# A change to a kernel

A Trainium2 kernel in raw Bass. Each change is traced through the code before it is run; then its result is given, and at the end why.

## The inputs

The reference program's inputs, by name, type and shape:

~~~text
x: float32 [8, 512, 512]
ctx_1024: float32 [8, 120, 512]
mask_Bx1xSxS2_ik1: int32 [8, 1, 512, 120]
L0_xattn_wq: float32 [512, 512]
L0_xattn_bq: float32 [512]
L0_xattn_wk: float32 [512, 512]
L0_xattn_bk: float32 [512]
L0_xattn_wv: float32 [512, 512]
L0_xattn_bv: float32 [512]
L0_xattn_wo: float32 [512, 512]
L0_xattn_bo: float32 [512]
L0_ffn_w1: float32 [2048, 512]
L0_ffn_b1: float32 [2048]
L0_ffn_w2: float32 [512, 2048]
L0_ffn_b2: float32 [512]
~~~

## The kernel

This version passes the check below. Parts that the changes do not touch are left out, as marked.

~~~python
from contextlib import ExitStack
import concourse.bass as bass
from concourse import mybir
ALU = mybir.AluOpType
ACT = mybir.ActivationFunctionType
F32 = mybir.dt.float32
F32R = mybir.dt.float32r
BF16 = mybir.dt.bfloat16
I32 = mybir.dt.int32
U8 = mybir.dt.uint8
AX_X = mybir.AxisListType.X
P = 128
# ... lines 13 to 20 left out
def xattn_bitffn_kernel(nc, x, ctx_in, mask, wq, bq, wk, bk, wv, bv, wo, bo, w1, b1, w2, b2, out):
    NB, S, D = x.shape
    S2 = ctx_in.shape[1]
    F = w1.shape[0]
    HD = 32
    HG = P // HD
    G = D // P
    T = S // P
    KD = D // P
    KF = F // P
    U = G * T
    CH = 512
    FC = F // CH
    GK = HG * S2
    SCALE = float(HD) ** -0.5
    assert S == CH and D == CH and GK <= CH and T == G and FC == 4 and KF == 16 and NB > 2
# ... lines 37 to 42 left out
    QR = 6
    TURNS, PROJ, MASK_AT, HIDE_AT, X_AT, CTX_AT, STATS_AT, LN1_AT = {}, {2: ("v", 0, 0)}, {}, {}, {}, {}, {}, {}
    for b in range(1, NB):
# ... lines 46 to 54 left out
        for u, (kind, k) in turns.items():
            TURNS[base + u] = (kind, b, k)
        for u, (kind, g) in proj.items():
            PROJ[base + u] = (kind, b, g)
# ... lines 59 to 80 left out
    YT = [("c", 0, 0), ("x", 0, 0), ("x", 0, 1), ("x", 0, 2), ("x", 0, 3), ("k", 0, 0)]
    FIRST = len(YT)
    AJ = [("k", 0, 0)] + [("q", 0, g) for g in range(G)]
    Y = [("x", 0, 0), ("k", 0, 0)]
    for n in range(NU):
# ... lines 86 to 95 left out
        if n in TURNS:
            YT.append(TURNS[n])
            Y.append(TURNS[n])
# ... lines 99 to 103 left out
    YT_N = {use: i for i, use in enumerate(YT)}
    AJ_N = {use: i for i, use in enumerate(AJ)}
    Y_N = {use: i for i, use in enumerate(Y)}
    YT_ACT = {use: i for i, use in enumerate(use for use in YT if use[0] != "k")}
    AJ_ACT = {use: i for i, use in enumerate(use for use in AJ if use[0] in ("q", "k", "o"))}
    with ExitStack() as stack:
        def sb(name, shape, dt=F32):
            return stack.enter_context(nc.sbuf_tensor(name, shape, dt))
        def psum(name, shape, dt=F32):
            return stack.enter_context(nc.psum_tensor(name, shape, dt))
        def sem(name):
            return stack.enter_context(nc.semaphore(name))
        ident = sb("ident", [P, P])
        neg_half = sb("neg_half", [P, T])
        masked_c = sb("masked_c", [P, 1])
        bq_col = sb("bq_col", [P, G])
        bk_col = sb("bk_col", [P, G])
        bv_row = sb("bv_row", [S2, D])
        bo_row = sb("bo_row", [P, D])
        b1_row = sb("b1_row", [P, F])
        b2_row = sb("b2_row", [P, D])
        wq_h = sb("wq_h", [P, KD, D], F32R)
# ... lines 126 to 132 stand in the diff
        w_abs = sb("w_abs", [P, 2, 4])
        w_mean = sb("w_mean", [P, 2])
        w_inv = sb("w_inv", [P, 2])
        w_deq = sb("w_deq", [P, 2])
        xn = sb("xn", [P, T, D])
        xnT_h = sb("xnT_h", [P, KD, S], F32R)
        xnT_l = sb("xnT_l", [P, KD, S], F32R)
        ctx_k = sb("ctx_k", [P, D])
# ... lines 141 to 154 stand in the diff
        bn1 = sb("bn1", [P, T, 6])
        mv1 = sb("mv1", [P, T, 2])
        ln1 = sb("ln1", [P, 3, T])
        x2 = sb("x2", [P, XR, D])
        yw = sb("yw", [P, 2, D])
        bn2 = sb("bn2", [P, T, 6])
        mv2 = sb("mv2", [P, T, 2])
        yq = sb("yq", [P, 6, T])
        y_deq = sb("y_deq", [P, 8])
        q_x = sb("q_x", [P, 2, D], BF16)
        q_xT = sb("q_xT", [P, 3, KD, P], BF16)
        hid = sb("hid", [P, 2, F])
        hs = sb("hs", [P, 7, T])
        h_deq = sb("h_deq", [P, T])
        q_h = sb("q_h", [P, F], BF16)
        q_hT = sb("q_hT", [P, 2, KF, P], BF16)
        ones = q_xT[:, 0, 0:2].rearrange("p k q -> p (k q)").bitcast(F32)
        mask0_in = yw[:].rearrange("p a d -> p (a d)").bitcast(I32)[:, 0:T * S2].rearrange("p (t c) -> p t c", t=T)
        stage = x2[:, 0:T].rearrange("p t d -> p (t d)")
        q_h_tail = xn[:, 0:2].rearrange("p t d -> p (t d)").bitcast(BF16)
        sq_tail = xn[:, 2:4].rearrange("p t d -> p (t d)").bitcast(BF16)
        ps_s = [psum(f"ps_s{i}", [P, CH]) for i in range(HG)]
        ps_t = psum("ps_t", [P, CH])
# ... lines 178 to 188 stand in the diff
        names += [f"piece{p}_in" for p in range(8)] + [f"first{t}_in" for t in range(T)]
        names += [f"res{i}_in" for i in range(XR)] + [f"out{i}" for i in range(XR)]
        names += [f"qxT{i}_in" for i in range(3)] + [f"qhT{i}_in" for i in range(2)]
        s = {n: sem(n) for n in names}
        def wait(eng, name, count):
            if count > 0:
                eng.wait_ge(s[name], count)
        x_v = x.rearrange("b (t p) d -> b p t d", p=P)
        xt_v = x.rearrange("b (t p) d -> b t p d", p=P)
        mask_v = mask.rearrange("b o (t p) k -> (b o) p t k", p=P)
        out_v = out.rearrange("b (t p) d -> b t p d", p=P)
        w1_v = w1.rearrange("(j c p) d -> j p c d", p=P, c=KF // 4)
# ... lines 201 to 206 stand in the diff
        Z0 = NU - UP0
        def y_bank(k):
            return ps_t if k >= NT - 4 and k % 2 == 0 else ps_y
        def rounded(k):
            return q_h_tail if k >= NT - 4 and k % 2 else q_h[:]
        def z_bank(j):
            return (ps_z, ps_s[0], ps_s[1])[(j - Z0) % 3] if j > Z0 else ps_z
        def turn_bank(use):
            i = YT_N[use]
            return (ps_t, ps_y, ps_z, ps_s[1], ps_s[2], ps_y)[i] if i < FIRST else ps_y
        def q_bank(a, g):
            return (ps_a, ps_s[3], ps_s[1], ps_s[2])[g] if a == 0 else ps_a
        def k_bank(a):
            return ps_t if a == 0 else ps_a
        def ready(p):
            if p in ROUND_DVE:
                return "w_ready_dve", ROUND_DVE.index(p) + 1
            return "w_ready_pool", ROUND_POOL.index(p) + 1
        block = stack.enter_context(nc.Block())
        @block.sync
        def _(sp):
            def load_piece(p):
                m, j = divmod(p, 4)
                if m == 0:
                    dst, src = piece_buf[p].rearrange("p (c d) -> p c d", d=D), w1_v[j]
                else:
                    dst, src = piece_buf[p], w2_v[j]
                sp.dma_start(dst, src).then_inc(s[f"piece{p}_in"], 16)
            def load_residual(k):
                b, t = divmod(k, T)
                if k == 2:
                    sp.wait_ge(s["wT_full"], 4 * (TURN.index(5) + 1))
                wait(sp, f"out{x2_at(k)}", 16 * (k // XR))
                sp.dma_start(x2[:, x2_at(k)], xt_v[b, t]).then_inc(s[f"res{x2_at(k)}_in"], 16)
            def turn_x(k):
                wait(sp, "qx_ready", k + 1)
                wait(sp, "z_full", FC * (k - 2))
                sp.dma_start_transpose(q_xT[:, k % 3], q_x[:, k % 2]).then_inc(s[f"qxT{k % 3}_in"], 16)
            def turn_h(k):
                if k == NT - 1:
                    sp.wait_ge(s["qh_last"], 1)
                else:
                    wait(sp, "qh_ready", k + 1)
                wait(sp, "y_full", k - 1)
                sp.dma_start_transpose(q_hT[:, k % 2], rounded(k)).then_inc(s[f"qhT{k % 2}_in"], 16)
            def store(k):
                b, t = divmod(k, T)
                wait(sp, "y_evac", k + 1)
                sp.dma_start(out_v[b, t], x2[:, x2_at(k)]).then_inc(s[f"out{x2_at(k)}"], 16)
            def slot(n):
                if n == 2:
                    sp.wait_ge(s["wT_full"], 4)
                    load_piece(6)
                if n == 3:
                    sp.wait_ge(s["wT_full"], 8)
                    load_piece(7)
                if n == 4:
                    sp.wait_ge(s["wo_split"], 1)
# ... lines 265 to 272 left out
                if k is not None:
                    load_residual(k)
                k = tile_at(n, QH0)
                if k is not None:
                    turn_h(k)
                if n in MASK_AT:
                    b = MASK_AT[n]
                    wait(sp, "turn_full", YT_N[("k", b, 0)] + 1)
                    sp.dma_start(mask_in, mask_v[b]).then_inc(s["mask_in"], 16)
                if n in X_AT:
                    b = X_AT[n]
                    wait(sp, "turn_full", YT_N[("x", b - 1, 3)] + 1)
                    sp.dma_start(xn[:], x_v[b]).then_inc(s["x_in"], 16)
                if n in CTX_AT:
                    b = CTX_AT[n]
                    wait(sp, "hidden_ready", b)
                    sp.dma_start(ctx_s, ctx_in[b]).then_inc(s["ctx_in"], 16)
            for t in range(T):
                sp.dma_start(xn[:, t], xt_v[0, t]).then_inc(s[f"first{t}_in"], 16)
# ... lines 292 to 298 stand in the diff
            sp.dma_start(wv_s[:], wv.rearrange("(k p) n -> p k n", p=P)).then_inc(s["wv_in"], 16)
            wait(sp, "turn_full", YT_N[("x", 0, 3)] + 1)
            sp.dma_start(xn[:], x_v[1]).then_inc(s["x_in"], 16)
            wait(sp, "turn_full", YT_N[("k", 0, 0)] + 1)
            sp.dma_start(ctx_s, ctx_in[1]).then_inc(s["ctx_in"], 16)
            sp.wait_ge(s["wq_split"], 1)
# ... lines 305 to 310 stand in the diff
                             ).then_inc(s["bias_in"], 16)
            for n in range(NU):
                slot(n)
            turn_x(29)
            store(26)
            turn_x(30)
            turn_h(28)
            turn_x(31)
            store(27)
            turn_h(29)
            turn_h(30)
            store(28)
            turn_h(31)
            for k in range(29, NT):
                store(k)
            for i in range(XR):
                wait(sp, f"out{i}", 16 * len(range((i - 4) % XR, NT, XR)))
        @block.tensor
        def _(pe):
            def wait_free(use):
                kind, a, k = use
                if kind == "x":
                    wait(pe, "xT_low", KD * a + k + 1)
# ... lines 334 to 340 stand in the diff
                    wait(pe, "y_evac", a + 1)
            def turn_free(use):
                if YT_N[use] >= FIRST or use[0] == "k":
                    wait_free(Y[Y_N[use] - 1])
                return turn_bank(use)
            def a_bank(use):
                i = AJ_N[use]
                if i >= 1:
                    kind, a, g = AJ[i - 1]
                    if kind == "w":
                        wait(pe, "x2_ready", a + 1)
                    elif kind == "o":
                        wait(pe, "oT_low", a + 1)
                    elif kind == "v":
                        wait(pe, "v_ready", a + 1)
                    else:
                        wait(pe, "a_evac", AJ_ACT[AJ[i - 1]] + 1)
                return ps_a
            def product3(bank, k, kinds):
                for i, (w, m) in enumerate(kinds):
                    last = nc.tensor.matmul(bank, w, m, start=(k == 0 and i == 0), stop=(k == KD - 1 and i == 2))
                return last
            def turn_xn(a, k):
                bank = turn_free(("x", a, k))
                wait(pe, "xn_ready", T * (a + 1))
                for t in range(T):
                    last = nc.tensor.transpose(bank[:, t * P:(t + 1) * P], xn[:, t, k * P:(k + 1) * P], ident[:])
                last.then_inc(s["turn_full"], 1)
            def turn_ctx(a):
                bank = turn_free(("c", a, 0))
                wait(pe, "ctx_in", 16 * (a + 1))
                for k in range(KD):
                    last = nc.tensor.transpose(bank[:, k * S2:(k + 1) * S2], ctx_s[:, k * P:(k + 1) * P],
                                               ident[0:S2, 0:S2])
                last.then_inc(s["turn_full"], 1)
            def turn_keys(a):
                bank = turn_free(("k", a, 0))
                wait(pe, "a_evac", AJ_ACT[("k", a, 0)] + 1)
                for g in range(G):
                    last = nc.tensor.transpose(bank[:, g * S2:(g + 1) * S2], ctx_s[:, g * P:(g + 1) * P],
                                               ident[0:S2, 0:S2])
# ... lines 382 to 390 stand in the diff
                if g == 0:
                    wait(pe, "xT_low", KD * (a + 1))
                for k in range(KD):
                    wh, wl = wq_h[:, k, g * P:(g + 1) * P], wq_l[:, k, g * P:(g + 1) * P]
                    last = product3(bank[:], k, ((wh, xnT_h[:, k]), (wh, xnT_l[:, k]), (wl, xnT_h[:, k])))
                last.then_inc(s["a_full"], 1)
            def scores(k):
                a = k // T
                wait(pe, "keyT_ready", a + 1)
                if k % T == 0:
                    wait(pe, "a_evac", AJ_ACT[("q", a, G - 1)] + 1)
                wait(pe, "exp_done", G * k)
                for g in range(G):
                    for i in range(HG):
                        rows = slice(i * HD, (i + 1) * HD)
                        last = nc.tensor.matmul(ps_s[i][:, g * S2:(g + 1) * S2], qT[rows, k % QR, g],
                                                keyT[rows, a % 2, g], start=True, stop=True)
                last.then_inc(s["sc_full"], 1)
            def turn_probs(n):
                if n == 0:
                    wait(pe, "a_evac", AJ_ACT[("k", 0, 0)] + 1)
                wait(pe, "p_evac", n)
                wait(pe, "prob_ready", n + 1)
                for g in range(G):
                    last = nc.tensor.transpose(ps_t[0:S2, g * P:(g + 1) * P], prob[:, n % 3, g * S2:(g + 1) * S2],
                                               ident[:])
                last.then_inc(s["p_full"], 1)
            def attend(k):
                a = k // T
                bank = a_bank(("o", k, 0))
                wait(pe, "v_ready", a + 1)
                wait(pe, "p_evac", G * k + HG)
                for g in range(G):
                    for i in range(HG):
                        h = g * HG + i
                        last = nc.tensor.matmul(bank[i * HD:(i + 1) * HD, g * P:(g + 1) * P],
                                                v_s[:, a % 2, h * HD:(h + 1) * HD], probT[0:S2, i, g],
                                                start=True, stop=True)
                last.then_inc(s["a_full"], 1)
            def project_out(k):
                bank = a_bank(("w", k, 0))
# ... lines 432 to 438 stand in the diff
                j = FC * k + c
                if j == 0:
                    pe.wait_ge(s["wT_act"], 16)
                    pe.wait_ge(s["wT_dve"], 8)
                if j <= Z0:
                    wait(pe, "z_evac", j)
                else:
                    wait(pe, "z_evac", j - 2)
                    if j <= Z0 + 2:
                        pe.wait_ge(s["exp_done"], NU)
                if c == 0:
                    wait(pe, f"qxT{k % 3}_in", 16 * (k // 3 + 1))
                bank = z_bank(j)
                for i in range(KD):
                    last = nc.tensor.matmul(bank[:], q_xT[:, k % 3, i], w1T[:, i, c * CH:(c + 1) * CH],
                                            start=(i == 0), stop=(i == KD - 1))
                last.then_inc(s["z_full"], 1)
            def ffn_down(k, half):
                if half == 0:
# ... lines 458 to 461 left out
                    else:
                        wait(pe, "p_evac", NU)
                        wait(pe, "y_evac", k - 1)
                    wait(pe, f"qhT{k % 2}_in", 16 * (k // 2 + 1))
                for f in range(8 * half, 8 * half + 8):
                    last = nc.tensor.matmul(y_bank(k)[:], q_hT[:, k % 2, f], w2T[:, f], start=(f == 0), stop=(f == KF - 1))
                if half == 1:
                    last.then_inc(s["y_full"], 1)
            def total_weights(m):
                pe.wait_ge(s["abs_act"], 2 * (m + 1))
                pe.wait_ge(s["abs_dve"], 2 * (m + 1))
                wait(pe, "xT_low", 2)
                wait(pe, "wT_act", 8 * m)
                nc.tensor.matmul(ps_z[:, 0:4], ones, w_abs[:, m], start=True, stop=True).then_inc(s["w_sum"], 1)
            def turn_piece(j, quarters):
                p = TURN[j]
                wait(pe, *ready(p))
                for q in quarters:
                    if q % 2 == 0:
                        wait(pe, "wT_act", 2 * j + q // 2)
                        bank = ps_z
                    else:
                        wait_free(Y[Y_N[("m", j, q)] - 1])
                        bank = ps_y
                    for c in range(4):
                        col = c * D + q * P if p < 4 else (4 * q + c) * P
                        last = nc.tensor.transpose(bank[:, c * P:(c + 1) * P], piece_buf[p][:, col:col + P], ident[:])
                    last.then_inc(s["wT_full"], 1)
            def slot(n):
                if n >= LAG:
                    turn_probs(n - LAG)
                k = tile_at(n, ATT0)
                if k is not None:
                    attend(k)
                if n == TOTAL_AT:
                    total_weights(1)
                if n in TURN_AT:
                    turn_piece(TURN_AT.index(n), (0, 1))
                if n >= UP0:
                    ffn_up((n - UP0) // FC, (n - UP0) % FC)
                if n % G == 0:
                    scores(n // G)
                if n in PROJ:
# ... lines 505 to 514 stand in the diff
                if n in TURN_AT:
                    turn_piece(TURN_AT.index(n), (2, 3))
                if n in TURNS:
                    kind, b, k = TURNS[n]
                    if kind == "x":
                        turn_xn(b, k)
                    elif kind == "c":
                        turn_ctx(b)
                    else:
                        turn_keys(b)
                for half in range(2):
                    k = tile_at(n, DOWN0 + half)
                    if k is not None:
                        ffn_down(k, half)
            def keep_busy(times):
                for _ in range(times):
                    nc.tensor.transpose(ps_s[0][:, 0:P], ident[:], ident[:])
            def first_q(w, m, i):
                for k in range(KD):
                    last = nc.tensor.matmul(ps_a[:], w[:, k, 0:P], m[:, k], start=(i == 0 and k == 0),
                                            stop=(i == 2 and k == KD - 1))
                return last
            pe.wait_ge(s["consts_pool"], 2)
            keep_busy(40)
            turn_ctx(0)
            keep_busy(12)
            for k in range(KD):
                turn_xn(0, k)
            pe.wait_ge(s["wq_high"], 1)
            wait(pe, "turn_evac", YT_ACT[("x", 0, 3)] + 1)
            first_q(wq_h, xnT_h, 0)
# ... lines 546 to 552 stand in the diff
            for g in range(1, G):
                project_q(0, g)
            total_weights(0)
            for n in range(NU):
                slot(n)
            turn_probs(NU - 3)
            ffn_up(28, 2)
            ffn_up(28, 3)
            project_out(30)
            turn_probs(NU - 2)
            ffn_up(29, 0)
            turn_probs(NU - 1)
            ffn_down(27, 0)
            attend(31)
            ffn_up(29, 1)
            project_out(31)
            ffn_up(29, 2)
            ffn_up(29, 3)
            ffn_down(27, 1)
            for c in range(FC):
                ffn_up(30, c)
            for c in range(FC):
                ffn_up(31, c)
            for k in range(28, NT):
                for half in range(2):
                    ffn_down(k, half)
        @block.scalar
        def _(act):
            def evac_turn(use):
                kind, a, k = use
                wait(act, "turn_full", YT_N[use] + 1)
                bank = turn_bank(use)
# ... lines 585 to 592 stand in the diff
                    wait(act, "a_full", AJ_N[("o", k - 1, 0)] + 1)
                wait(act, "p_full", n + 1)
                nc.scalar.copy(probT[0:S2, i], ps_t[0:S2, :].rearrange("p (g q) -> p g q", g=G)
                               ).then_inc(s["p_evac"], 1)
            def evac_q(a, g):
                wait(act, "a_full", AJ_N[("q", a, g)] + 1)
                first = T * a % QR
                whole = min(T, QR - first)
                last = nc.scalar.activation(qT[:, first:first + whole, g],
                                            q_bank(a, g)[:, 0:whole * P].rearrange("p (t q) -> p t q", q=P),
                                            ACT.Identity, bias=bq_col[:, g:g + 1], scale=SCALE)
                if whole < T:
                    last = nc.scalar.activation(qT[:, 0:T - whole, g],
                                                ps_a[:, whole * P:CH].rearrange("p (t q) -> p t q", q=P),
                                                ACT.Identity, bias=bq_col[:, g:g + 1], scale=SCALE)
# ... lines 608 to 614 stand in the diff
            def exps(n):
                wait(act, "sc_max", n + 1)
                wait(act, "p_full", n - 2)
                for g in range(G):
                    last = nc.scalar.activation(prob[:, n % 3, g * S2:(g + 1) * S2],
                                                ps_s[n % HG][:, g * S2:(g + 1) * S2], ACT.Exp,
                                                bias=nmax[:, n % 4, g:g + 1], accum_out=psums[:, n % 4, g:g + 1])
                last.then_inc(s["exp_done"], 1)
            def gelu(k):
                wait(act, "z_evac", FC * (k + 1))
                nc.scalar.activation(hid[:, k % 2], hid[:, k % 2], ACT.Gelu).then_inc(s["gelu_done"], 1)
            def square_h(k):
                wait(act, "gelu_done", k + 1)
                if k >= NT - 4:
                    wait(act, "sq_done", k)
                elif k > 0:
                    wait(act, f"qhT{(k - 1) % 2}_in", 16 * ((k - 1) // 2 + 1))
                nc.scalar.activation(sq_tail if k >= NT - 4 else q_h[:], hid[:, k % 2], ACT.Square, accum_out=hs[:, 0, k % T:k % T + 1]
                                     ).then_inc(s["sq_done"], 1)
# ... lines 634 to 648 left out
            def slot(n):
                if n - 1 in TURN_AT:
                    evac_piece(TURN_AT.index(n - 1), 2)
                if n - 1 in PROJ and PROJ[n - 1][0] == "k" and n % G != 3:
                    evac_keys(PROJ[n - 1][1])
                if n - 1 in PROJ and PROJ[n - 1][0] == "q" and n % G != 3:
                    evac_q(*PROJ[n - 1][1:])
                if n - 1 in TURNS and TURNS[n - 1][0] != "k":
                    evac_turn(TURNS[n - 1])
# ... lines 658 to 666 left out
                if n == 3:
                    act.wait_ge(s["wo_in"], 16)
                    nc.scalar.copy(wo_h[:], stage.rearrange("p (k n) -> p k n", k=KD)).then_inc(s["wo_high"], 1)
                if n in PROJ and PROJ[n][0] == "k" and n % G == 2:
                    evac_keys(PROJ[n][1])
                if n in PROJ and PROJ[n][0] == "q" and n % G == 2:
# ... lines 673 to 685 left out
            for k in range(KD):
# ... lines 687 to 693 left out
            evac_q(0, 2)
            evac_q(0, 3)
            for n in range(NU):
                slot(n)
            exps(NU - 1)
            evac_probs(NU - 3)
            evac_probs(NU - 2)
            gelu(28)
            evac_probs(NU - 1)
            evac_o(31)
            square_h(28)
            for k in range(29, NT):
                gelu(k)
                square_h(k)
        @block.vector
        def _(dve):
            v = nc.vector
            def xT_low(a, k):
# ... lines 712 to 721 stand in the diff
                wait(dve, "a_full", AJ_N[("v", a, 0)] + 1)
                v.tensor_tensor(v_s[:, a % 2], ps_a[0:S2, :], bv_row[:], ALU.add).then_inc(s["v_ready"], 1)
            def add_bk(a):
                wait(dve, "turn_full", YT_N[("k", a, 0)] + 1)
                v.tensor_tensor(keyT[:, a % 2],
                                turn_bank(("k", a, 0))[:, 0:G * S2].rearrange("p (g c) -> p g c", g=G),
                                bk_col[:].unsqueeze(2).to_broadcast([P, G, S2]), ALU.add
                                ).then_inc(s["keyT_ready"], 1)
            def ln1_stats(a, t):
                if a == 0:
                    dve.wait_ge(s[f"first{t}_in"], 16)
                else:
                    wait(dve, "x_in", 16 * a)
                v.bn_stats(out=bn1[:, t], in_=xn[:, t]).then_inc(s["ln1_part"], 1)
                wait(dve, "ln1_part", T * a + t + 1)
                v.bn_aggr(out=mv1[:, t], in_=bn1[:, t]).then_inc(s["ln1_stats"], 1)
            def hide(a, src):
                wait(dve, "mask_in", 16 * (a + 1))
                v.tensor_scalar(hidden_key[:, a % 2], src, 0.0, None, ALU.is_equal).then_inc(s["hidden_ready"], 1)
            def softmax_max(n):
                k, i = divmod(n, G)
                sc = ps_s[i][:, 0:GK].rearrange("p (g c) -> p g c", g=G)
# ... lines 744 to 746 left out
                v.copy_predicated(sc, hidden_key[:, k // T % 2, k % T].unsqueeze(1).to_broadcast([P, G, S2]),
                                  masked_c[:].unsqueeze(2).to_broadcast([P, G, S2])).then_inc(s["sc_masked"], 1)
# ... lines 749 to 754 left out
            def residual(k):
                wait(dve, "xres_ready", k + 1)
                wait(dve, "a_full", AJ_N[("w", k, 0)] + 1)
                v.tensor_tensor(x2[:, x2_at(k)], ps_a[:], x2[:, x2_at(k)], ALU.add).then_inc(s["x2_ready"], 1)
# ... lines 759 to 764 left out
            def ln2_scales(k):
# ... lines 766 to 768 left out
                v.tensor_scalar(yw[:, k % 2], x2[:, x2_at(k)], mv2[:, t, 0:1], None, ALU.subtract
# ... lines 770 to 811 left out
            def weight_scales(m):
# ... lines 813 to 816 left out
                v.tensor_scalar(w_mean[:, m:m + 1], w_mean[:, m:m + 1], 1.0 / (D * F), QUANT_FLOOR, ALU.mult, ALU.max
# ... lines 818 to 837 left out
            def evac_piece(j, q):
                m, r = divmod(TURN[j], 4)
                dve.wait_ge(s["wT_full"], 4 * j + q + 1)
                if m == 0:
                    dst, src = w1T[:, q, r * CH:(r + 1) * CH], ps_y[:]
                else:
                    dst = w2T[:, 4 * q:4 * q + 4, r * P:(r + 1) * P]
                    src = ps_y[:].rearrange("p (c d) -> p c d", c=4)
                v.tensor_scalar(dst, src, -MAGIC, None, ALU.add).then_inc(s["wT_dve"], 1)
            def slot(n):
                k = tile_at(n, RES0)
                if k is not None:
                    residual(k)
                if n > 1:
                    invert_sums(n - 2)
                k = tile_at(n, LOW0)
                if k is not None and (n in PROJ or n not in TURNS):
                    oT_low(k)
                k = tile_at(n, YOUT0)
                if k is not None:
                    evac_down(k)
                k = tile_at(n, LOW0)
                if k is not None and n not in PROJ and n in TURNS:
                    oT_low(k)
                if n - 1 in TURN_AT:
                    evac_piece(TURN_AT.index(n - 1), 3)
                if n - 1 in PROJ and PROJ[n - 1][0] == "v":
                    add_bv(PROJ[n - 1][1])
                if n - 1 in TURNS and TURNS[n - 1][0] == "k":
# ... lines 867 to 872 stand in the diff
                    weight_scales(1)
                if n >= UP0:
                    evac_up((n - UP0) // FC, (n - UP0) % FC)
                if n in TURN_AT:
                    evac_piece(TURN_AT.index(n), 1)
                if n % G == 0:
                    softmax_max(n)
                if n in ROUND_DVE_AT:
                    round_piece(ROUND_DVE_AT[n])
                if n == 3:
                    dve.wait_ge(s["wo_high"], 1)
                    v.tensor_tensor(wo_l[:], stage.rearrange("p (k n) -> p k n", k=KD), wo_h[:].bitcast(F32),
                                    ALU.subtract).then_inc(s["wo_split"], 1)
                if n in SUM_DVE_AT:
                    sum_abs(SUM_DVE_AT[n])
                k = tile_at(n, ABS0)
                if k is not None:
                    h_scale(k)
                k = tile_at(n, LN20)
# ... lines 892 to 896 left out
                if n in HIDE_AT:
                    hide(HIDE_AT[n], mask_in)
                if n in STATS_AT:
                    b, tiles = STATS_AT[n]
                    for t in tiles:
                        ln1_stats(b, t)
            v.memset(masked_c[:], MASKED_SCORE).then_inc(s["consts_dve"], 1)
            for t in range(T):
                ln1_stats(0, t)
            for half in range(2):
                dve.wait_ge(s["ln1_math"], 3 * half + 3)
                for t in (2 * half, 2 * half + 1):
                    v.tensor_scalar(xn[:, t], xn[:, t], ln1[:, 2, t:t + 1], ln1[:, 1, t:t + 1], ALU.add, ALU.mult
                                    ).then_inc(s["xn_ready"], 1)
            dve.wait_ge(s["bias_col_in"], 32)
            v.tensor_scalar(bq_col[:], bq_col[:], SCALE, None, ALU.mult).then_inc(s["bias_ready"], 1)
            for k in range(KD):
                xT_low(0, k)
            dve.wait_ge(s["wq_high"], 1)
# ... lines 916 to 921 stand in the diff
            weight_scales(0)
            for n in range(NU):
                if n == UP0:
                    dve.wait_ge(s["bias_in"], 48)
                slot(n)
            evac_down(26)
            oT_low(30)
            invert_sums(NU - 2)
            evac_up(28, 2)
            evac_up(28, 3)
            invert_sums(NU - 1)
            residual(30)
            evac_up(29, 0)
            ln2_stats(30)
            ln2_scales(30)
            oT_low(31)
            evac_up(29, 1)
            h_scale(28)
# ... lines 940 to 959 left out
        def _(pool):
            gp = nc.gpsimd
            def ln1_factors(a, lo, hi, done):
                wait(pool, "ln1_stats", T * a + hi)
                gp.tensor_scalar(ln1[:, 0, lo:hi], mv1[:, lo:hi, 1], LN_EPS, 1.0, ALU.add, ALU.mult
                                 ).then_inc(s["ln1_math"], 1)
                wait(pool, "ln1_math", done + 1)
                gp.tensor_tensor(ln1[:, 1, lo:hi], ln1[:, 0, lo:hi], neg_half[:, lo:hi], ALU.pow
                                 ).then_inc(s["ln1_math"], 1)
                gp.tensor_scalar(ln1[:, 2, lo:hi], mv1[:, lo:hi, 0], -1.0, 0.0, ALU.mult, ALU.add
                                 ).then_inc(s["ln1_math"], 1)
                wait(pool, "ln1_math", done + 3)
            def ln1_apply(tiles):
                for t in tiles:
                    gp.tensor_scalar(xn[:, t], xn[:, t], ln1[:, 2, t:t + 1], ln1[:, 1, t:t + 1], ALU.add, ALU.mult
                                     ).then_inc(s["xn_ready"], 1)
            def add_bo(k):
                wait(pool, f"res{x2_at(k)}_in", 16 * (k // XR + 1))
                gp.tensor_tensor(x2[:, x2_at(k)], x2[:, x2_at(k)], bo_row[:], ALU.add).then_inc(s["xres_ready"], 1)
            def round_x(k):
                t = k % T
                wait(pool, "y_scales", 2 * k + 2)
                gp.tensor_scalar(yw[:, k % 2], yw[:, k % 2], yq[:, 2, t:t + 1], MAGIC, ALU.mult, ALU.add
# ... lines 983 to 986 left out
                gp.tensor_scalar(q_x[:, k % 2], yw[:, k % 2], 1.0, -MAGIC, ALU.mult, ALU.add
                                 ).then_inc(s["qx_ready"], 1)
            def y_factor(k):
                t = k % T
                wait(pool, "ln2_stats", k + 1)
                gp.tensor_scalar(yq[:, 3, t:t + 1], mv2[:, t, 1:2], 1.0 + RMS_EPS, RMS_EPS * LN_EPS, ALU.mult, ALU.add
                                 ).then_inc(s["y_math"], 1)
                wait(pool, "y_math", 3 * k + 1)
                gp.tensor_tensor(yq[:, 4, t:t + 1], yq[:, 3, t:t + 1], neg_half[:, 0:1], ALU.pow
                                 ).then_inc(s["y_math"], 1)
                wait(pool, "y_math", 3 * k + 2)
                gp.tensor_tensor(yq[:, 5, t:t + 1], yq[:, 4, t:t + 1], yq[:, 0, t:t + 1], ALU.mult
                                 ).then_inc(s["y_math"], 1)
                wait(pool, "y_math", 3 * k + 3)
                gp.tensor_scalar(y_deq[:, k % 8:k % 8 + 1], yq[:, 5, t:t + 1], QUANT_FLOOR, w_deq[:, 0:1], ALU.max,
                                 ALU.mult).then_inc(s["ydeq_ready"], 1)
            def add_b2(k):
                wait(pool, "y_sub", k + 1)
                gp.tensor_tensor(x2[:, x2_at(k)], x2[:, x2_at(k)], b2_row[:], ALU.add).then_inc(s["x2b2_ready"], 1)
            def normalize(n):
                wait(pool, "inv_ready", n + 1)
                pr = prob[:, n % 3].rearrange("p (h c) -> p h c", h=HG)
                gp.tensor_tensor(pr, pr, pinv[:, n % 4].unsqueeze(2).to_broadcast([P, HG, S2]), ALU.mult
                                 ).then_inc(s["prob_ready"], 1)
            def round_h(k):
# ... lines 1012 to 1014 left out
                gp.tensor_scalar(hid[:, k % 2], hid[:, k % 2], hs[:, 5, t:t + 1], MAGIC, ALU.mult, ALU.add
# ... lines 1016 to 1021 left out
                gp.tensor_scalar(rounded(k), hid[:, k % 2], 1.0, -MAGIC, ALU.mult, ALU.add).then_inc(s["qh_ready"], 1)
            def h_factor(k):
# ... lines 1024 to 1027 left out
                gp.tensor_scalar(hs[:, 1, t:t + 1], hs[:, 0, t:t + 1], 1.0 / F, RMS_EPS, ALU.mult, ALU.add
                                 ).then_inc(s["h_rms"], 1)
                wait(pool, "h_rms", 3 * k + 1)
                gp.tensor_tensor(hs[:, 2, t:t + 1], hs[:, 1, t:t + 1], neg_half[:, 0:1], ALU.pow
                                 ).then_inc(s["h_rms"], 1)
                wait(pool, "h_rms", 3 * k + 2)
                gp.tensor_tensor(hs[:, 6, t:t + 1], hs[:, 3, t:t + 1], hs[:, 2, t:t + 1], ALU.mult
                                 ).then_inc(s["h_rms"], 1)
                wait(pool, "h_rms", 3 * k + 3)
                gp.tensor_scalar(h_deq[:, t:t + 1], hs[:, 6, t:t + 1], QUANT_FLOOR, w_deq[:, 1:2], ALU.max, ALU.mult
                                 ).then_inc(s["hdeq_ready"], 1)
            def round_piece(p):
# ... lines 1040 to 1043 left out
                gp.tensor_scalar(piece, piece, w_inv[:, m:m + 1], MAGIC, ALU.mult, ALU.add
                                 ).then_inc(s["w_round_pool"], 1)
                pool.wait_ge(s["w_round_pool"], i + 1)
                gp.tensor_scalar(piece, piece, MAGIC + 1.0, MAGIC - 1.0, ALU.min, ALU.max
                                 ).then_inc(s["w_ready_pool"], 1)
            def slot(n):
# ... lines 1050 to 1064 left out
                if k is not None:
                    add_b2(k)
                k = tile_at(n, BO0)
                if k is not None:
                    if k == 0:
                        pool.wait_ge(s["bias_in"], 48)
                    add_bo(k)
                for b, half in LN1_AT.get(n, ()):
                    if half == 0:
                        ln1_factors(b, 0, T, 3 * b + 3)
                    ln1_apply((2 * half, 2 * half + 1))
            gp.memset(ident[:], 0.0).then_inc(s["consts_pool"], 1)
            pool.wait_ge(s["consts_pool"], 1)
            gp.affine_select(out=ident[:], in_=ident[:], compare_op=ALU.not_equal, fill=1.0, base=0,
                             pattern=[[-1, P]], channel_multiplier=1).then_inc(s["consts_pool"], 1)
            gp.memset(neg_half[:], -0.5).then_inc(s["consts_pool"], 1)
            gp.memset(ones, 1.0).then_inc(s["consts_pool"], 1)
            pool.wait_ge(s["consts_pool"], 4)
            for half in range(2):
# ... lines 1084 to 1089 stand in the diff
            normalize(NU - 2)
            round_x(29)
            normalize(NU - 1)
            y_factor(29)
            h_factor(27)
            add_bo(31)
            add_b2(29)
            round_x(30)
            y_factor(30)
            round_h(28)
            round_x(31)
            y_factor(31)
            h_factor(28)
            round_h(29)
            round_h(30)
            add_b2(30)
            add_b2(31)
            for k in range(29, NT):
                h_factor(k)
# ... lines 1109 to 1111 left out
def kernel(**inputs):
# ... lines 1113 to 1118 left out
    for name in _INS:
        a = _np.ascontiguousarray(inputs[name])
        arrays[f"in_{name}_dram"] = a
        args.append(nc.dram_tensor(f"in_{name}_dram", a.shape, _mybir.dt.from_np(a.dtype), kind="ExternalInput").ap())
    for i, (shape, dtype) in enumerate(_OUTS):
        dt = _mybir.dt.from_np(_np.dtype(dtype))
        args.append(nc.dram_tensor(f"out_{i}_dram", shape, dt, kind="ExternalOutput").ap())
# ... lines 1126 to 1128 left out
~~~

## The check

Each version is built for the chip and then run in the instruction-level simulator with its race detector on. The run must end, and the outputs must be finite and agree with the reference within bounds. A version can fail by a data race, a semaphore race, a deadlock, NaN or inf, wrong values, a read of memory that it has not written, or a refusal by the build. The simulator fills memory that was never written with NaN and refuses most reads of bytes that still belong to an earlier tile.

## Change 1, to the kernel above

~~~diff
--- before.py
+++ after.py
@@ -126,7 +126,8 @@
         wq_l = sb("wq_l", [P, KD, D], F32R)
         wo_h = sb("wo_h", [P, KD, D], F32R)
         wo_l = sb("wo_l", [P, KD, D], F32R)
-        wk_s = sb("wk_s", [P, KD, D])
+        wk_h = sb("wk_h", [P, KD, D], F32R)
+        wk_l = sb("wk_l", [P, KD, D], F32R)
         wv_s = sb("wv_s", [P, KD, D])
         w1T = sb("w1T", [P, KD, F], BF16)
         w2T = sb("w2T", [P, KF, D], BF16)
@@ -141,14 +142,16 @@
         ctx_s = ctx_k[0:S2]
         mask_in = ctx_k[:].bitcast(I32)[:, 0:T * S2].rearrange("p (t c) -> p t c", t=T)
         ctxT = sb("ctxT", [P, KD, S2])
+        ctxT_h = sb("ctxT_h", [P, KD, S2], F32R)
+        ctxT_l = sb("ctxT_l", [P, KD, S2], F32R)
         keyT = sb("keyT", [P, 2, G, S2])
         v_s = sb("v_s", [S2, 2, D])
         hidden_key = sb("hidden_key", [P, 2, T, S2], U8)
         qT = sb("qT", [P, QR, G, P])
         prob = sb("prob", [P, 3, GK])
         probT = sb("probT", [P, HG, G, P])
-        oT_h = sb("oT_h", [P, 2, G, P], F32R)
-        oT_l = sb("oT_l", [P, 2, G, P], F32R)
+        oT_h = sb("oT_h", [P, G, P], F32R)
+        oT_l = sb("oT_l", [P, G, P], F32R)
         nmax = sb("nmax", [P, 4, HG])
         psums = sb("psums", [P, 4, HG])
         pinv = sb("pinv", [P, 4, HG])
@@ -178,11 +181,11 @@
         ps_a = psum("ps_a", [P, CH])
         ps_z = psum("ps_z", [P, CH])
         ps_y = psum("ps_y", [P, CH])
-        names = """wq_in wk_in wv_in wo_in wq_high wq_split wo_high wo_split bias_in bv_in
+        names = """wq_in wk_in wv_in wo_in wq_high wq_split wk_high wk_split wo_high wo_split bias_in bv_in
             bias_col_in x_in ctx_in mask_in consts_pool consts_dve bias_ready
             abs_act abs_dve w_sum w_stats w_round_dve w_round_pool w_ready_dve w_ready_pool wT_full wT_act wT_dve
             ln1_part ln1_stats ln1_math xn_ready hidden_ready
-            p_full p_evac turn_full turn_evac xT_low keyT_ready a_full a_evac v_ready oT_low
+            p_full p_evac turn_full turn_evac xT_low keyT_ready ctx_plain ctx_low a_full a_evac v_ready oT_low
             sc_full sc_masked sc_max exp_done inv_ready prob_ready
             xres_ready x2_ready ln2_part ln2_stats y_sub y_abs y_scales y_magic qx_ready y_math ydeq_ready x2b2_ready
             z_full z_evac gelu_done sq_done h_abs h_scales h_magic qh_ready h_rms hdeq_ready y_full y_evac last_magic qh_last""".split()
@@ -201,6 +204,7 @@
         w2_v = w2.rearrange("(j p) f -> j p f", p=P)
         raw2 = [w2T[:, 8 * i:8 * i + 8].rearrange("p k d -> p (k d)").bitcast(F32) for i in range(2)]
         raw_h = q_hT[:].rearrange("p a k q -> p (a k q)").bitcast(F32)
+        wk_raw = raw_h.rearrange("p (k n) -> p k n", k=KD)
         piece_buf = (hid[:, 0], hid[:, 1], raw2[0], raw2[1], raw_h, stage, hid[:, 0], hid[:, 1])
         def x2_at(k):
             return (k + 4) % XR
@@ -292,7 +296,7 @@
             sp.dma_start(ctx_s, ctx_in[0]).then_inc(s["ctx_in"], 16)
             sp.dma_start(stage.rearrange("p (k n) -> p k n", k=KD), wq.rearrange("(k p) n -> p k n", p=P)
                          ).then_inc(s["wq_in"], 16)
-            sp.dma_start(wk_s[:], wk.rearrange("(k p) n -> p k n", p=P)).then_inc(s["wk_in"], 16)
+            sp.dma_start(wk_raw, wk.rearrange("(k p) n -> p k n", p=P)).then_inc(s["wk_in"], 16)
             sp.dma_start(mask0_in, mask_v[0]).then_inc(s["mask_in"], 16)
             for p in range(4):
                 load_piece(p)
@@ -305,6 +309,8 @@
             sp.dma_start(stage.rearrange("p (k n) -> p k n", k=KD), wo.rearrange("(k p) n -> p k n", p=P)
                          ).then_inc(s["wo_in"], 16)
             sp.dma_start(bv_row[:], bv.rearrange("(a d) -> a d", a=1).to_broadcast([S2, D])).then_inc(s["bv_in"], 16)
+            sp.wait_ge(s["wk_split"], 1)
+            wait(sp, "a_full", AJ_N[("k", 0, 0)] + 1)
             load_piece(4)
             for v, dst in ((bo, bo_row), (b1, b1_row), (b2, b2_row)):
                 sp.dma_start(dst[:], v.rearrange("(a d) -> a d", a=1).to_broadcast([P, v.shape[0]])
@@ -334,7 +340,8 @@
                 elif kind == "k":
                     wait(pe, "keyT_ready", a + 1)
                 elif kind == "c":
-                    wait(pe, "turn_evac", YT_ACT[use] + 1)
+                    wait(pe, "ctx_plain", a)
+                    wait(pe, "ctx_low", a)
                 elif kind == "m":
                     wait(pe, "wT_dve", 2 * a + k // 2 + 1)
                 else:
@@ -382,9 +389,19 @@
                 last.then_inc(s["turn_full"], 1)
             def project_ctx(a, what, w):
                 bank = k_bank(a) if what == "k" and a == 0 else a_bank((what, a, 0))
-                wait(pe, "turn_evac", YT_ACT[("c", a, 0)] + 1)
+                if a == 0:
+                    wait(pe, "turn_evac", YT_ACT[("c", 0, 0)] + 1)
+                else:
+                    wait(pe, "ctx_plain", a)
                 for k in range(KD):
                     last = nc.tensor.matmul(bank[0:S2, :], ctxT[:, k], w[:, k], start=(k == 0), stop=(k == KD - 1))
+                last.then_inc(s["a_full"], 1)
+            def project_keys(a):
+                bank = a_bank(("k", a, 0))
+                wait(pe, "ctx_low", a)
+                for k in range(KD):
+                    ch, cl = ctxT_h[:, k], ctxT_l[:, k]
+                    last = product3(bank[0:S2, :], k, ((ch, wk_h[:, k]), (ch, wk_l[:, k]), (cl, wk_h[:, k])))
                 last.then_inc(s["a_full"], 1)
             def project_q(a, g):
                 bank = q_bank(a, g) if a == 0 else a_bank(("q", a, g))
@@ -432,7 +449,7 @@
                 if k == 0:
                     pe.wait_ge(s["wo_split"], 1)
                 for g in range(KD):
-                    oh, ol = oT_h[:, k % 2, g], oT_l[:, k % 2, g]
+                    oh, ol = oT_h[:, g], oT_l[:, g]
                     last = product3(bank[:], g, ((oh, wo_h[:, g]), (oh, wo_l[:, g]), (ol, wo_h[:, g])))
                 last.then_inc(s["a_full"], 1)
             def ffn_up(k, c):
@@ -505,10 +522,12 @@
                     kind, b, g = PROJ[n]
                     if kind == "q":
                         project_q(b, g)
+                    elif kind == "k":
+                        project_keys(b)
                     else:
-                        if kind == "v" and b == 0:
+                        if b == 0:
                             pe.wait_ge(s["wv_in"], 16)
-                        project_ctx(b, kind, wk_s if kind == "k" else wv_s)
+                        project_ctx(b, "v", wv_s)
                 k = tile_at(n, WO0)
                 if k is not None:
                     project_out(k)
@@ -546,7 +565,7 @@
             pe.wait_ge(s["xT_low"], KD)
             first_q(wq_h, xnT_l, 1)
             pe.wait_ge(s["wk_in"], 16)
-            project_ctx(0, "k", wk_s)
+            project_ctx(0, "k", wk_raw)
             pe.wait_ge(s["wq_split"], 1)
             first_q(wq_l, xnT_h, 2).then_inc(s["a_full"], 1)
             turn_keys(0)
@@ -585,8 +604,12 @@
                 if kind == "x":
                     nc.scalar.copy(xnT_h[:, k], bank[:]).then_inc(s["turn_evac"], 1)
                 else:
-                    nc.scalar.copy(ctxT[:], bank[:, 0:KD * S2].rearrange("p (k c) -> p k c", k=KD)
-                                   ).then_inc(s["turn_evac"], 1)
+                    rows = bank[:, 0:KD * S2].rearrange("p (k c) -> p k c", k=KD)
+                    if a == 0:
+                        nc.scalar.copy(ctxT[:], rows).then_inc(s["turn_evac"], 1)
+                    else:
+                        nc.scalar.copy(ctxT_h[:], rows).then_inc(s["turn_evac"], 1)
+                        nc.scalar.copy(ctxT[:], rows).then_inc(s["ctx_plain"], 1)
             def evac_probs(n):
                 k, i = divmod(n, G)
                 if i == 0 and k > 0:
@@ -608,7 +631,7 @@
                 last.then_inc(s["a_evac"], 1)
             def evac_o(k):
                 wait(act, "a_full", AJ_N[("o", k, 0)] + 1)
-                nc.scalar.copy(oT_h[:, k % 2], ps_a[:].rearrange("p (g q) -> p g q", g=G)).then_inc(s["a_evac"], 1)
+                nc.scalar.copy(oT_h[:], ps_a[:].rearrange("p (g q) -> p g q", g=G)).then_inc(s["a_evac"], 1)
             def evac_keys(a):
                 wait(act, "a_full", AJ_N[("k", a, 0)] + 1)
                 nc.scalar.copy(ctx_s, k_bank(a)[0:S2, :]).then_inc(s["a_evac"], 1)
@@ -712,10 +735,14 @@
                 wait(dve, "turn_evac", YT_ACT[("x", a, k)] + 1)
                 v.tensor_tensor(xnT_l[:, k], turn_bank(("x", a, k))[:], xnT_h[:, k].bitcast(F32), ALU.subtract
                                 ).then_inc(s["xT_low"], 1)
+            def ctx_low(a):
+                wait(dve, "ctx_plain", a)
+                v.tensor_tensor(ctxT_l[:], ps_y[:, 0:KD * S2].rearrange("p (k c) -> p k c", k=KD),
+                                ctxT_h[:].bitcast(F32), ALU.subtract).then_inc(s["ctx_low"], 1)
             def oT_low(k):
                 wait(dve, "a_evac", AJ_ACT[("o", k, 0)] + 1)
-                v.tensor_tensor(oT_l[:, k % 2], ps_a[:].rearrange("p (g q) -> p g q", g=G),
-                                oT_h[:, k % 2].bitcast(F32), ALU.subtract).then_inc(s["oT_low"], 1)
+                v.tensor_tensor(oT_l[:], ps_a[:].rearrange("p (g q) -> p g q", g=G),
+                                oT_h[:].bitcast(F32), ALU.subtract).then_inc(s["oT_low"], 1)
             def add_bv(a):
                 if a == 0:
                     dve.wait_ge(s["bv_in"], 16)
@@ -867,6 +894,8 @@
                     add_bk(TURNS[n - 1][1])
                 if n % G:
                     softmax_max(n)
+                if n - 1 in TURNS and TURNS[n - 1][0] == "c":
+                    ctx_low(TURNS[n - 1][1])
                 if n - 1 in TURNS and TURNS[n - 1][0] == "x":
                     xT_low(*TURNS[n - 1][1:])
                 if n == SCALES_AT:
@@ -916,6 +945,8 @@
             v.tensor_tensor(wq_l[:], stage.rearrange("p (k n) -> p k n", k=KD), wq_h[:].bitcast(F32), ALU.subtract
                             ).then_inc(s["wq_split"], 1)
             hide(0, mask0_in)
+            dve.wait_ge(s["wk_high"], 1)
+            v.tensor_tensor(wk_l[:], wk_raw, wk_h[:].bitcast(F32), ALU.subtract).then_inc(s["wk_split"], 1)
             sum_abs(1)
             add_bk(0)
             sum_abs(3)
@@ -1084,6 +1115,8 @@
                 ln1_factors(0, 2 * half, 2 * half + 2, 3 * half)
             pool.wait_ge(s["wq_in"], 16)
             gp.tensor_copy(wq_h[:], stage.rearrange("p (k n) -> p k n", k=KD)).then_inc(s["wq_high"], 1)
+            pool.wait_ge(s["wk_in"], 16)
+            gp.tensor_copy(wk_h[:], wk_raw).then_inc(s["wk_high"], 1)
             round_piece(0)
             for n in range(NU):
                 slot(n)
~~~

### Trace

1. The hunks, in order.
- `wk_s` (8192 B) becomes `wk_h` and `wk_l`, F32R, 8192 B each.
- New `ctxT_h`, `ctxT_l` [P, KD, S2]; `oT_h`, `oT_l` lose their two-slot axis.
- New semaphores `wk_high`, `wk_split`, `ctx_plain`, `ctx_low`.
- `wk_raw` is a view of `raw_h`, the bytes of `q_hT` and of `piece_buf[4]`.
- SP loads `wk` into `wk_raw`.
- SP waits `wk_split` 1 and `a_full` 1 before `load_piece(4)`.
- `wait_free` for "c" waits `ctx_plain` a and `ctx_low` a (bank `ps_y`).
- `project_ctx` waits `ctx_plain` for a > 0; new `project_keys` writes `ps_a[0:S2]`.
- `project_out` reads unslotted `oT`.
- PROJ "k" goes to `project_keys`.
- The first key projection reads `wk_raw`.
- `evac_turn` copies `ps_y` twice for a > 0.
- `evac_o` and `oT_low` are unslotted; new DVE `ctx_low`.
- `ctx_low` is called one slot after a "c" turn.
- DVE writes `wk_l`; Pool writes `wk_h`.

2. Can piece 4 overwrite `wk_raw` early? `q_hT` is 2·16·128·2 = 8192 B, 2048 words, which rearrange to [P, 4, 512]. It has three readers. PE reads after `pe.wait_ge(s["wk_in"], 16)`, and `project_ctx(0, "k", wk_raw)` makes the first `a_full` increment; `AJ_N[("k",0,0)]` is 0, so SP waits for 1. Pool reads after `wk_in` and raises `wk_high`. DVE reads after `wk_high` and raises `wk_split`, which therefore covers Pool too. The two new SP waits close it. Neither producer needs anything that SP issues after those waits, so no cycle forms.

3. Counts of the new semaphores. Batch 0 raises neither `ctx_plain` nor `ctx_low`. The tail names tile 31, so there are 8 batches. Batch 1 brings each to 1, batch 4 to 4, batch 7 to 7, and every wait asks for `a`. Each has one incrementing engine. `turn_evac` still rises once per "c" turn, so `YT_ACT` stays valid.

4. Do ACT and DVE meet on `ps_y`? The Trainium skill, "PSUM — Partial Sum Buffer", states that two engines on one bank and quadrant collide even when both only read. `wait(dve, "ctx_plain", a)` holds `ctx_low` until the second ACT copy has finished. The first copy, which writes `ctxT_h`, sits ahead of it in the ScalarE queue, which that page calls strict FIFO; this is the weakest link here, because the increment is on the later instruction. The next PE writer of `ps_y` waits for both semaphores in `wait_free`.

5. Rewrites of `ctxT_h` and `ctxT_l`. For batch 2, ACT waits `turn_full` of ("c",2,0). That transpose follows `project_keys(1)` on PE, matmuls complete in program order, and `project_keys(1)` waited `ctx_low` 1. Both earlier readers are done. `ctxT_l` is written later still, behind `ctx_plain` 2. `project_keys` has no wait on `wk_split`; `ctx_low` 1 comes from DVE many waited instructions after the `wk_l` write, which itself followed `wk_high`. The slot tables `turns` and `proj` are left out, so a cycle through `ctx_low` cannot be traced in full; the printed DVE slot puts it just ahead of `xT_low`.

6. One slot for `oT`: does `evac_o(k+1)` land before `project_out(k)` reads? The tail fixes the timing. `turn_probs(NU - 3)` opens it, so LAG is 3, and `attend(k)` needs `p_evac` 4k+4, hence slot 4k+6 or later. `attend(30)` is inside the loop and `project_out(30)` precedes `attend(31)` in the tail. On DVE `residual(29)` is inside the loop, first in its slot. This places `project_out(k)` between `attend(k)` and `attend(k+1)`, though `ATT0` and `WO0` themselves are left out. `evac_o(k+1)` waits `a_full` of ("o",k+1,0), which fires after the matmuls of `project_out(k)`; `oT_low(k+1)` follows through `a_evac`. No overlap on the printed order.

7. Legality. Pool copies SBUF to SBUF and touches no PSUM. `ctx_low` has one PSUM tensor input. All three products in `project_keys` pair F32R with F32R, 512 columns, one bank, `start` only at k = 0, i = 0. The DMA into `wk_raw` is F32 to F32 and needs no cast. On an F32R stationary operand of S2 columns the Trainium skill does not say more, so that point stays open.

8. SBUF space, bytes per partition. D = S = 512, F = 2048, QR = 6. `XR` is left out, but `load_residual` waits for the `stage` piece at k == 2, where `x2_at(2)` = 6 % XR first re-enters slots 0 to 3, so XR = 6.
- 8192 each: `b1_row`, `wq_h`, `wq_l`, `wo_h`, `wo_l`, `wk_h`, `wk_l`, `wv_s`, `xn`, `xnT_h`, `xnT_l`, `probT`, `q_hT`: 106496.
- 16384 each: `w1T`, `w2T`, `hid`: 49152, running 155648.
- 12288 each: `qT`, `x2`: 180224.
- 4096 each: `v_s`, `yw`, `q_h`, and the `oT` pair: 196608.
- 2048 each: `bv_row`, `bo_row`, `b2_row`, `ctx_k`, `q_x`: 206848.
- `q_xT` 3072, `ident` 512: 210432.
- The small statistics and constants: 860, giving 211292.
- Per unit of S2: three `ctxT` tensors 48, `keyT` 32, `hidden_key` 8, `prob` 48: 136.

The new total is 211292 + 136·S2. The old total is 207196 + 104·S2: one 8192 tensor fewer, 4096 more in `oT`, two `ctxT` tensors fewer.

9. The limit. The Trainium skill, "SBUF — State Buffer", gives 224 KiB active less 16 KiB of descriptor scratch, about 208 KiB, 212992 B. The old version passes, so under this limit S2 is at most 55. The new version leaves 1700 B for the S2 terms, so it fits only for S2 of 12 or less, before any alignment padding. S2 = 16 gives 213468, S2 = 32 gives 215644, S2 = 48 gives 217820; all exceed the limit, while the old totals 208860, 210524 and 212188 fit. The halving of `oT` returns 4096 B against 8192 + 32·S2 added. The construction of `nc` is not printed. If the full 229376 B were usable, even S2 = 128 would fit at 228700; nothing printed shows such a setting, and the existing aliases, down to the 512 B `ones` placed inside `q_xT`, point to little room.

10. Weighing. Steps 2 to 6 find each new access ordered by a printed wait; the riskiest, piece 4 landing on `wk_raw`, is closed by `sp.wait_ge(s["wk_split"], 1)` and the `a_full` wait. The space total of step 9 is met at allocation, before any instruction runs and on every schedule, for every S2 from 13 to 55. The open F32R point of step 7 would also be a refusal by the build. A deadlock through the unseen slot tables ranks below these. The forecast is that the build refuses the kernel for lack of SBUF, with a pass as the alternative if S2 is very small or the usable size is larger than documented.

Verdict before the run: the build refuses it (chance of passing: 32 in 100).

### Result

The version passed the check. It also gave the right result on a Trainium2 chip.

## Why change 1 passed

A near version failed with a data race:

~~~text
PsumBankConflict: PSUM bank conflict (core 0): DVE READ(ps_y) and the earlier Activation READ(ps_y) both use PSUM bank 7, partitions 0-31, and nothing orders them: the earlier instruction is Activation instruction #27 and engine DVE is only synchronized with Activation instructions through #26.
Prior Instruction I-5224 : ACT TensorCopy out=[dt.float32@ctxT_set:[[480, 128], [1, 480]]] in=[dt.float32@ps_y_set:[[512, 128], [1, 480]]]  update:S[ctx_plain]++1
[cut]
~~~

From that version to this one:

~~~diff
--- before.py
+++ after.py
@@ -737,5 +737,5 @@
                                 ).then_inc(s["xT_low"], 1)
             def ctx_low(a):
-                wait(dve, "turn_evac", YT_ACT[("c", a, 0)] + 1)
+                wait(dve, "ctx_plain", a)
                 v.tensor_tensor(ctxT_l[:], ps_y[:, 0:KD * S2].rearrange("p (k c) -> p k c", k=KD),
                                 ctxT_h[:].bitcast(F32), ALU.subtract).then_inc(s["ctx_low"], 1)
~~~

The tightest place is `ps_y` after a "c" turn with a > 0. `evac_turn` now reads that bank twice on ScalarE: the copy to `ctxT_h` raises `turn_evac`, and the copy to `ctxT` raises `ctx_plain`. `ctx_low` then reads the bank on VectorE.

The rule stands in the message and in the Trainium skill, "PSUM — Partial Sum Buffer": two engines must not use one bank and quadrant at once, even when both only read. `wait(dve, "ctx_plain", a)` keeps it, because that increment sits on the last ScalarE read.

The near version waited on `turn_evac`, which only the first copy raises. The message names the pair: DVE is synchronized through Activation #26, and #27 is I-5224, the copy from `ps_y` to `ctxT` carrying `S[ctx_plain]++1`. `xT_low` waits on `turn_evac` safely, since an "x" turn has one copy. The near version on a chip: not run.

Space also holds. I-5224 writes 480 columns of `ctxT`, so KD·S2 = 480 and S2 = 120. The total is 211292 + 136·120 = 227612 B before padding, 1764 B under the 229376 B active. The old kernel already took 219676 B, above the 212992 B left with descriptor scratch reserved, so that smaller figure did not bind these builds.

The trace in hindsight. Step 9 went wrong: "The old version passes, so under this limit S2 is at most 55." Step 10 then ranked that total as met "on every schedule". The sums of step 8 recount correctly; the limit was assumed. The Trainium skill, "SBUF — State Buffer", calls the 16 KiB the SWDGE descriptor carveout and gives 208 KiB for the case where it is reserved. `GK <= CH` bounds S2 at 128, and step 9 had itself computed 228700 B for that case, which fits the active size. The construction of `nc` is left out, so a refusal was possible only, and should not have outranked steps 2 to 6. Why the scratch did not bind is likely that setting; no run shows it. Step 4 named the right line.

To carry over. When a change adds a second ScalarE read of a PSUM bank, check that the VectorE reader of the same bank and quadrant is ordered against the last ScalarE read too, for example by a wait on that read's increment. Before forecasting an SBUF refusal in a kernel whose construction of `nc` is not printed, test the total against both about 208 KiB and 229376 B.
